# A change to a kernel

A Trainium2 kernel in raw Bass. Each change is traced through the code before it is run; then its result is given, and at the end why.

## The inputs

From the reference program:

~~~python
kernel_name = 'mk_macaron_d2_jaxref_r8_fcd4b0'
~~~

The reference program's inputs, by name, type and shape:

~~~text
L0_attn_x: float32 [16, 256, 128]
L0_attn_Wq: float32 [256, 128]
L0_attn_bq: float32 [256]
L0_attn_Wk: float32 [256, 128]
L0_attn_bk: float32 [256]
L0_attn_Wv: float32 [128, 128]
L0_attn_bv: float32 [128]
L0_attn_Wo: float32 [128, 128]
L0_attn_bo: float32 [128]
L0_attn_head_norm_w: float32 [16, 8]
L0_attn_lq1: float32 [16, 8]
L0_attn_lk1: float32 [16, 8]
L0_attn_lq2: float32 [16, 8]
L0_attn_lk2: float32 [16, 8]
L0_ffn_router_w: float32 [8, 128]
L0_ffn_experts_bias: float32 [8]
L0_ffn_w1: float32 [8, 128, 256]
L0_ffn_w3: float32 [8, 128, 256]
L0_ffn_w2: float32 [8, 256, 128]
L0_ffn_sw1: float32 [1, 128, 256]
L0_ffn_sw3: float32 [1, 128, 256]
L0_ffn_sw2: float32 [1, 256, 128]
L1_attn_q_w: float32 [128, 128]
L1_attn_k_w: float32 [128, 128]
L1_attn_v_w: float32 [128, 128]
L1_attn_o_w: float32 [128, 128]
L1_attn_cs_w1: float32 [32, 128]
L1_attn_cs_b1: float32 [32]
L1_attn_cs_w2: float32 [16, 32]
L1_attn_cs_b2: float32 [16]
L1_attn_decay_params: float32 [16, 8]
L1_ffn_ln_gamma: float32 [128]
L1_ffn_ln_beta: float32 [128]
L1_ffn_fc1_q: int32 [128, 512]
L1_ffn_fc1_scales: float32 [1, 512]
L1_ffn_fc1_bias: float32 [512]
L1_ffn_fc2_q: int32 [512, 128]
L1_ffn_fc2_scales: float32 [4, 128]
L1_ffn_fc2_bias: float32 [128]
~~~

## The kernel

This version passes the check below. Parts that the changes do not touch are left out, as marked.

~~~python
from contextlib import ExitStack
import numpy as np
import concourse.bass as bass
from concourse import mybir
F32 = mybir.dt.float32
F32R = mybir.dt.float32r
F16 = mybir.dt.float16
BF16 = mybir.dt.bfloat16
I32 = mybir.dt.int32
ALU = mybir.AluOpType
ACT = mybir.ActivationFunctionType
AX = mybir.AxisListType
P = 128
# ... lines 14 to 16 left out
REGION = 4096 + 256
PAD = 16
SLOT = 256
SLOTS = 39
ROW = 2 * P + 4
NO_TOKEN = 1 << 20
LAMBDA_INIT = 0.8 - 0.6
# ... lines 24 to 31 left out
    def sem(self, name):
        sem = self.nc.alloc_semaphore(f"{self.prefix}_{name}")
        self.sems.append(sem)
        return sem
    def sb(self, name, shape, dt):
        return self.ctx.enter_context(self.nc.sbuf_tensor(f"{self.prefix}_{name}", shape, dt))
    def ps(self, name, shape, dt):
        return self.ctx.enter_context(self.nc.psum_tensor(f"{self.prefix}_{name}", shape, dt))
def wait_apart(engine, sem, value, made):
    if not isinstance(value, int):
        value = engine.compute_val(value)
        engine.wait_ge(made, 1)
    engine.wait_ge(sem, value)
class Steps:
    def __init__(self, engine, sem, per_round):
        self.engine, self.sem, self.per_round = engine, sem, per_round
    def begin(self, g):
        self.g, self.k = g, 0
    def __call__(self, instruction, apart=None):
        instruction.then_inc(self.sem, 1)
        self.k += 1
        value = self.g * self.per_round + self.k
        if apart is None:
            self.engine.wait_ge(self.sem, value)
        else:
            wait_apart(self.engine, self.sem, value, apart)
    def end(self):
        assert self.k == self.per_round, self.k
class ExpertWeights:
    def __init__(self, nc, ctx, w, tiles):
        self.w = w
        D, E = w["router_T"].shape
        NE, H = E + 1, w["w1"].shape[2]
        NC = H // P
        nm = Names(nc, ctx, "exp")
# ... lines 67 to 74 left out
        self.earlier = nm.sb("earlier", [P, P], F16)
# ... lines 76 to 84 left out
        self.before = nm.sb("before", [P, P], F32)
        self.consts_in = nm.sem("consts_in")
        rows = E * REGION + P * PAD + P
        pairs = 2 * P * tiles
        self.xs = nc.dram_tensor("exp_xs", [rows, ROW], F16, kind="Internal").ap()
# ... lines 90 to 102 left out
def sorted_moe(nc, tag, x, ident, neghalf, made, ew, first_layer, fetched_here, x_in=None, later=None):
# ... lines 104 to 108 left out
    NT = x.shape[1] - TG
    NG = NT // TG
    TB = 2 * TG
    BATCHES = [(0, 1), (1, 2)] + [(g, g + 2) for g in range(2, NG, 2)]
    NB = len(BATCHES)
# ... lines 114 to 126 left out
    with ExitStack() as ctx:
        nm = Names(nc, ctx, tag)
# ... lines 129 to 151 left out
        rows = nm.sb("rows", [P, 2, NT], I32)
# ... lines 153 to 232 left out
        x_added = nm.sem("x_added")
# ... lines 234 to 603 left out
        def _(pe):
# ... lines 605 to 646 left out
            def shared_down(g):
# ... lines 648 to 650 left out
                for t in range(TG):
                    n = 0
                    cols = slice(t * P, (t + 1) * P)
# ... lines 654 to 686 left out
            def expert_down(s):
# ... lines 688 to 691 left out
                for j in range(J):
                    n = 0
                    for c in range(NC):
                        cols = slice(c * SLOT + j * P, c * SLOT + (j + 1) * P)
# ... lines 696 to 735 left out
class LaterWeights:
    def __init__(self, nc, ctx, w):
        self.w = w
        F = w["fc1_q"].shape[1]
        NF, (D, CS) = w["wv_f"].shape[0], w["cs_w1T"].shape
        nm = Names(nc, ctx, "later")
# ... lines 742 to 745 left out
        self.cols = nm.sb("cols", [P, 2 + F // P], F32)
# ... lines 747 to 753 left out
        D, QKV = w["wqkv"].shape
        HD = w["rope_cos"].shape[2]
        self.wqkv = nm.sb("wqkv", [P, QKV], F32)
        self.qkv_bias = nm.sb("qkv_bias", [P, QKV], F32)
        self.diff_wo = nm.sb("diff_wo", [P, P], F32)
        self.wo_bias = nm.sb("wo_bias", [P, P], F32)
        self.head_w = nm.sb("head_w", [P, 1], F32)
        self.rope_cos = nm.sb("rope_cos", [P, 2, HD], F32)
        self.rope_sin = nm.sb("rope_sin", [P, 2, HD], F32)
# ... lines 763 to 792 left out
def dequantized_weights(nc, ctx, later):
    F = later.q1.shape[1]
    NC = F // P
    nm = Names(nc, ctx, "deq")
    q1, q2, s1, s2, cols, bias2 = later.q1, later.q2, later.s1, later.s2, later.cols, later.bias2
# ... lines 798 to 832 left out
def quantized_ffn(nc, tag, x, ident, neghalf, made, w, out_tiles=None, stored=None):
    NC = w["hi1"].shape[1] // P
    NG = x.shape[1] // TG - 1
    with ExitStack() as ctx:
        nm = Names(nc, ctx, tag)
# ... lines 838 to 883 left out
        def _(pool):
# ... lines 885 to 890 left out
            def add_bias(g):
                pool.wait_ge(x_kept, g + 1)
                xs = x[:, g * TG:(g + 1) * TG]
# ... lines 894 to 907 left out
        def _(a):
# ... lines 909 to 913 left out
            def silu(g, c):
# ... lines 915 to 917 left out
                nc.scalar.activation(y[:, g % 2, c], y_ps[:, c], ACT.Silu, bias=w["bias1"][:, c:c + 1]).then_inc(y_ready, 1)
            def keep_x(g):
                a.wait_ge(keep_ready, g + 1)
                a.wait_ge(hn_ready, g + 1)
                for t in range(TG):
                    xt = x[:, g * TG + t]
# ... lines 924 to 935 left out
        def _(dve):
# ... lines 937 to 969 left out
            def low(g):
                dve.wait_ge(hT_hi_ready, g + 1)
                nc.vector.tensor_tensor(hT_lo[:, g % 2], t_ps[:], hT_hi[:, g % 2].bitcast(F32), ALU.subtract).then_inc(hT_ready, 1)
            def add_z(g):
                dve.wait_ge(z_ready, g + 1)
                dve.wait_ge(x_biased, g + 1)
                xs = x[:, g * TG:(g + 1) * TG].rearrange("p t d -> p (t d)")
                nc.vector.scalar_tensor_tensor(xs, z_ps[:, g % 2], 0.25, xs, ALU.mult, ALU.add).then_inc(z_added, 1)
# ... lines 978 to 1002 left out
        def _(pe):
# ... lines 1004 to 1019 left out
            def down(g):
# ... lines 1021 to 1023 left out
                for t in range(TG):
                    cols = slice(t * P, (t + 1) * P)
                    for c in range(NC):
                        last = nc.tensor.matmul(z_ps[:, g % 2, cols], y[:, g % 2, c, cols], w["w2"][:, c], start=(c == 0), stop=(c == NC - 1))
# ... lines 1028 to 1037 left out
def diff_attention(nc, tag, x, ident, neghalf, made, later, ew):
    HEADS, HD = 16, 8
    MAPS = 2 * HEADS
    CH = MAPS // 4
    S = 2 * P
    NB = (x.shape[1] - TG) // 2
    STEPS = 24
    HALF = 12
    LAG = 4
# ... lines 1047 to 1053 stand in the diff
    with ExitStack() as ctx:
        nm = Names(nc, ctx, tag)
        qkv_bias, wo_bias, head_w, lam_in = later.qkv_bias, later.wo_bias, later.head_w, later.lam_in
        rope_cos, rope_sin = later.rope_cos, later.rope_sin
        wqkv_hi = nm.sb("wqkv_hi", [P, QKV], F32R)
        wqkv_lo = nm.sb("wqkv_lo", [P, QKV], F32R)
        wo = nm.sb("wo", [P, P], F32)
# ... lines 1061 to 1067 stand in the diff
        mv = nm.sb("mv", [P, 2, 2], F32)
        var = nm.sb("var", [P, 2], F32)
        rstd = nm.sb("rstd", [P, 2], F32)
# ... lines 1071 to 1077 stand in the diff
        by_sin = nm.sb("by_sin", [P, 2, 2 * MAPS, HD], F32)
        rot = nm.sb("rot", [P, 2, 2 * MAPS, HD], F32)
        q_pack = nm.sb("q_pack", [P, 2, 2, MAPS, PACK], F16)
        k_pack = nm.sb("k_pack", [P, 2, MAPS, PACK], F16)
        qT = nm.sb("qT", [P, 2, CH, S], F16)
        qmT = nm.sb("qmT", [P, 2, CH, S], F16)
        kT = nm.sb("kT", [P, CH, S], F16)
        k_one = nm.sb("k_one", [P, 2, 4, CH, S], F16)
# ... lines 1086 to 1092 stand in the diff
        rms = nm.sb("rms", [P, 2, HEADS], F32)
        on = nm.sb("on", [P, 2, HEADS, HD], F32)
        onT = nm.sb("onT", [P, S], F32)
# ... lines 1096 to 1098 left out
        m_ps = nm.ps("m_ps", [P, 2, 512], F32)
        m16 = [m_ps[:, i].bitcast(F16) for i in range(2)]
# ... lines 1101 to 1104 left out
        packs_ready = nm.sem("packs_ready")
        prepared = nm.sem("prepared")
# ... lines 1107 to 1110 left out
        d_own = nm.sem("d_own")
        var_ready = nm.sem("var_ready")
        rstd_ready = nm.sem("rstd_ready")
        xn_ready = nm.sem("xn_ready")
        xT_in_psum = nm.sem("xT_in_psum")
# ... lines 1116 to 1124 stand in the diff
        pack_lo_q = nm.sem("pack_lo_q")
        packT_in_psum = nm.sem("packT_in_psum")
        packT_ready = nm.sem("packT_ready")
# ... lines 1128 to 1130 left out
        qmT_in_psum = nm.sem("qmT_in_psum")
# ... lines 1132 to 1135 left out
        v_ready = nm.sem("v_ready")
# ... lines 1137 to 1139 left out
        o_weighted = nm.sem("o_weighted")
# ... lines 1141 to 1144 left out
        onT_ready = nm.sem("onT_ready")
        y_in_psum = nm.sem("y_in_psum")
        x_added = nm.sem("x_added")
# ... lines 1148 to 1151 left out
        def below(b, n):
            return isinstance(b, int) and b < n
        def unit(u):
            half, k = divmod(u, HALF)
# ... lines 1156 to 1159 left out
        def _(sp):
            sp.wait_ge(packs_ready, 6)
            def turn(A, B, C, D, par):
                if A is None:
                    return
                if below(A, 2) and A == 1:
                    sp.wait_ge(packs_ready, 7)
                for half in range(2):
                    wait_apart(sp, packT_ready, A * 4 + (4 if half else 1), made)
                    if C is not None:
                        wait_apart(sp, st_ready, C * STEPS + HALF * (half + 1), made)
                    for r in range(4):
                        rows, ch = slice(32 * r, 32 * r + 32), slice(4 * half, 4 * half + 4)
                        sp.dma_start(k_one[rows, par, r, ch], kT[rows, ch]).then_inc(k_one_ready[half], 16)
                if ew and A + 2 < NB:
# ... lines 1175 to 1178 left out
            for half in range(2):
                sp.wait_ge(k_one_ready[half], NB * 64)
        @block.gpsimd
        def _(pool):
# ... lines 1183 to 1185 left out
            def rms_of(b, half, j):
                if j == 0:
# ... lines 1188 to 1193 stand in the diff
            pool.wait_ge(packs_ready, 4)
            nc.gpsimd.memset(v[:, :, :, :, HD:HD + 1].rearrange("p a b c d -> p (a b c) d"), 1.0).then_inc(packs_ready, 1)
            nc.gpsimd.memset(k_pack[:, :, :, 3 * HD:3 * HD + 1].rearrange("p a b c -> p (a b) c"), 1.0).then_inc(packs_ready, 1)
            def turn(A, B, C, D, par):
                for u in range(STEPS):
                    if C is not None:
                        key, m0, n = unit(u)
                        wait_apart(pool, exp_ready, C * STEPS + u + 1, made)
                        pr = prob[:, u % RING].rearrange("p (m q) -> p m q", m=n)[:, :, 0:P]
# ... lines 1203 to 1210 stand in the diff
                                                               q_pack[:, par, j, :, 0:HD], ALU.subtract)
                            last.then_inc(pack_lo_q, 1)
                        if u == 21:
# ... lines 1214 to 1231 stand in the diff
                        rms_of(D, 1, u - 7)
            turns(pool, turn)
        @block.scalar
        def _(a):
            a.wait_ge(lam_summed, 1)
            nc.scalar.activation(lam_exp[:], lam_sum[:], ACT.Exp).then_inc(lam_exped, 1)
            def turn(A, B, C, D, par):
                for u in range(STEPS):
                    if D is not None and u == 3:
                        a.wait_ge(pv_done, (D + 1) * PAIRS)
                        a.wait_ge(o_in_psum, D * 2 + 1)
                        nc.scalar.activation(oT[:, 0], ot_ps[:, 0], ACT.Copy).then_inc(oT_copied, 1)
                    if C is not None:
                        a.wait_ge(st_ready, C * STEPS + u + 1)
                        if not (below(C, 1) and u < RING):
                            a.wait_ge(pv_done, C * PAIRS + (u - RING) // 2 + 1)
                        nc.scalar.activation(prob[:, u % RING], st_ps[:, u % 2], ACT.Exp, scale=SCALE).then_inc(exp_ready, 1)
                        if u == 1:
                            a.wait_ge(qmT_in_psum, C * 2 + 2)
                            nc.scalar.activation(qmT[:, par, :, 0:P], m16[1].rearrange("p (c q) -> p c q", q=P),
                                                 ACT.Copy).then_inc(qmT_ready, 1)
                        if u == 14:
                            a.wait_ge(pv_done, C * PAIRS + PAIRS // 2)
                            if not below(C, 1):
# ... lines 1256 to 1286 stand in the diff
                                    a.wait_ge(k_one_ready[half], A * 64)
                            nc.scalar.activation(kT[:, 0:4], m16[0].rearrange("p (c q) -> p c q", q=S),
                                                 ACT.Copy).then_inc(packT_ready, 1)
                        if u in (20, 21):
                            j = u - 20
                            a.wait_ge(packT_in_psum, A * 4 + 2 + j)
                            nc.scalar.activation(qT[:, par, :, j * P:(j + 1) * P], m16[1 - j].rearrange("p (c q) -> p c q", q=P),
                                                 ACT.Copy).then_inc(packT_ready, 1)
                    if B is not None and u == 22:
                        a.wait_ge(qmT_in_psum, B * 2 + 1)
                        nc.scalar.activation(qmT[:, 1 - par, :, P:], m16[1].rearrange("p (c q) -> p c q", q=P),
                                             ACT.Copy).then_inc(qmT_ready, 1)
                    if A is not None and u == 23:
                        a.wait_ge(packT_in_psum, A * 4 + 4)
                        nc.scalar.activation(kT[:, 4:8], m16[0].rearrange("p (c q) -> p c q", q=S),
                                             ACT.Copy).then_inc(packT_ready, 1)
            turns(a, turn)
        @block.vector
        def _(dve):
# ... lines 1306 to 1312 stand in the diff
                    last = nc.vector.bn_stats(stats[:, j], x[:, b * 2 + j])
                a_step(last, made)
# ... lines 1315 to 1322 left out
            once(nc.vector.tensor_copy(wqkv_hi[:], later.wqkv[:]))
            nc.vector.tensor_reduce(lam_sum[:], lam_in[:, 0:2], op=ALU.add, axis=AX.X).then_inc(lam_summed, 1)
            nc.vector.tensor_tensor(wqkv_lo[:], later.wqkv[:], wqkv_hi[:].bitcast(F32), ALU.subtract)
# ... lines 1326 to 1336 stand in the diff
                if i == 0:
                    dve.wait_ge(fetched, A * 16)
                else:
                    dve.wait_ge(fetch_added, A * 4 - 2)
                for t in range(2):
                    n = A * 2 + 2 + t
                    nc.vector.scalar_tensor_tensor(x[:, n], yg[:, t, i], ew.gate[:, i, n:n + 1], x[:, n],
                                                   ALU.mult, ALU.add).then_inc(fetch_added, 1)
            def maxima(B, u, par):
                dve.wait_ge(s_ready, B * STEPS + u + 1)
                j, m0, n = (1, 2 * u, 2) if u < 16 else (0, 4 * (u - 16), 4)
                nc.vector.tensor_reduce(q_pack[:, par, j, m0:m0 + n, 3 * HD], s_ps[:, u % 2].rearrange("p (m k) -> p m k", m=n),
# ... lines 1349 to 1371 stand in the diff
                        dve.wait_ge(pv_done, (D + 1) * PAIRS if u == 3 else C * PAIRS + PAIRS // 2)
                        if u == 3:
                            dve.wait_ge(o_in_psum, D * 2 + 1)
                        elif not below(C, 1):
                            dve.wait_ge(o_in_psum, C * 2)
                        nc.vector.tensor_copy(oT[:, 1], ot_ps[:, 1]).then_inc(oT_copied, 1)
# ... lines 1378 to 1385 stand in the diff
                        if u == 20:
                            statistics(A + 1)
                        if u == 0:
                            dve.wait_ge(rstd_ready, A + 1)
                            for j in range(2):
                                last = nc.vector.tensor_scalar(xn[:, j], x[:, A * 2 + j], mv[:, j, 0:1], rstd[:, j:j + 1],
                                                               ALU.subtract, ALU.mult)
                            last.then_inc(xn_ready, 1)
                        if u == 3:
                            dve.wait_ge(xT_hi_ready, A + 1)
# ... lines 1396 to 1425 stand in the diff
                                                               k_pack[:, j, :, 0:HD], ALU.subtract)
                            last.then_inc(pack_lo, 1)
                    if D is not None:
                        if u == 6:
# ... lines 1430 to 1454 stand in the diff
            def scores(B, u, par):
                if not (below(B, 1) and u < 2):
                    pe.wait_ge(max_ready, B * STEPS + u - 1)
                if u == 0:
                    pe.wait_ge(packT_ready, B * 4 + 3)
                    pe.wait_ge(k_one_ready[0], B * 64 + 64)
                if u == 8:
                    pe.wait_ge(k_one_ready[1], B * 64 + 64)
# ... lines 1463 to 1491 left out
            def values(b, pair, par):
                u = 2 * pair
                pe.wait_ge(prob_ready, b * STEPS + u + 2)
                if u == 0:
                    pe.wait_ge(v_ready, b + 1)
# ... lines 1497 to 1501 left out
                for part in ((1,) if key else (1, 0)):
                    for w in (u, u + 1):
                        _, m0, n = unit(w)
                        pr = prob[:, w % RING].rearrange("p (m q) -> p m q", m=n)
                        for i in range(n):
                            c, r = divmod((m0 + i) % 16, 4)
                            col = (c % 2) * S + part * P
                            src = pr[:, i, 0:P] if key else pr[:, i, part * P:(part + 1) * P]
                            last = nc.tensor.matmul(ot_ps[32 * r:32 * r + 32, c // 2, col:col + P],
                                                    v[:, par, key, (m0 + i) // 2], src,
                                                    start=bool(key) and c % 2 == 0, stop=not key, skip_group_check=True)
                last.then_inc(pv_done, 1)
            def turn(A, B, C, D, par):
                for u in range(STEPS):
                    if B is not None:
                        scores(B, u, 1 - par)
                    if C is not None:
                        if u == 0:
                            pe.wait_ge(max_ready, (C + 1) * STEPS)
                            pe.wait_ge(qmT_ready, C * 2 + 1)
                            for c in range(CH):
                                last = nc.tensor.transpose(m16[1][:, c * P:(c + 1) * P],
                                                           q_pack[:, par, 0, 4 * c:4 * c + 4].rearrange("p m e -> p (m e)"), ident_h[:])
                            last.then_inc(qmT_in_psum, 1)
                        scores_T(C, u, par)
                    if u % 2 == 0 and u >= LAG and C is not None:
# ... lines 1528 to 1541 stand in the diff
                            if A is not None:
                                pe.wait_ge(xT_ready, A + 1)
                            if C is not None:
                                pe.wait_ge(qmT_ready, C * 2 + 2)
                            pe.wait_ge(o_weighted, D * 2 + 1)
# ... lines 1547 to 1555 stand in the diff
                                                           oT[:, c // 2, (c % 2) * S + j * P:(c % 2) * S + (j + 1) * P], ident[:])
                        last.then_inc(o_in_psum, 1)
                    if u in (7, 10) and A is not None:
# ... lines 1559 to 1593 stand in the diff
                            for j in range(2):
                                last = nc.tensor.transpose(m16[0][:, c * S + j * P:c * S + (j + 1) * P],
                                                           k_pack[:, j, 4 * (h4 + c):4 * (h4 + c) + 4].rearrange("p m e -> p (m e)"), ident_h[:])
                        last.then_inc(packT_in_psum, 1)
# ... lines 1598 to 1604 stand in the diff
                                                       q_pack[:, par, j, 4 * c:4 * c + 4].rearrange("p m e -> p (m e)"), ident_h[:])
                        last.then_inc(packT_in_psum, 1)
                    if B is not None and u == 21:
                        pe.wait_ge(max_ready, B * STEPS + 16)
                        if A is not None:
                            pe.wait_ge(packT_ready, A * 4 + 2)
                        elif C is not None:
                            pe.wait_ge(o_weighted, C * 2 + 1)
                        for c in range(CH):
                            last = nc.tensor.transpose(m16[1][:, c * P:(c + 1) * P],
                                                       q_pack[:, 1 - par, 1, 4 * c:4 * c + 4].rearrange("p m e -> p (m e)"), ident_h[:])
                        last.then_inc(qmT_in_psum, 1)
            turns(pe, turn)
def linear_attention(nc, tag, x, ident, neghalf, made, later):
# ... lines 1619 to 1621 left out
    S = 2 * P
# ... lines 1623 to 1627 left out
    with ExitStack() as ctx:
        nm = Names(nc, ctx, tag)
        w_in, c_in, wo, cs2, b1, rows = later.lin_w, later.lin_c, later.lin_wo, later.lin_cs2, later.lin_b1, later.lin_rows
# ... lines 1631 to 1660 left out
        prepared = nm.sem("prepared")
# ... lines 1662 to 1681 left out
        v_ready = nm.sem("v_ready")
# ... lines 1683 to 1685 left out
        x_added = nm.sem("x_added")
# ... lines 1687 to 1720 left out
        def _(a):
            a.wait_ge(later.lin_in, later.LIN_LOADS)
            nc.scalar.activation(tbase[:], rows[:, 1:2], ACT.Tanh, scale=0.5).then_inc(base_ready, 1)
# ... lines 1724 to 1731 left out
            def high(g, b):
                a.wait_ge(xT_in_psum, g + 1)
                nc.scalar.activation(xT_hi[:, b], tkq_ps[:], ACT.Copy).then_inc(xT_hi_ready, 1)
# ... lines 1735 to 1737 left out
            def decay(g, b):
# ... lines 1739 to 1744 left out
                nc.scalar.activation(inside, th[:].rearrange("p (s t) -> p s t", t=S)[:, :, 1:], ACT.Identity,
                                     bias=lam_shift[:, 0:1], scale=lam_scale[:, 0:1]).then_inc(lam_raw, 1)
# ... lines 1747 to 1780 left out
        def _(dve):
            once = Steps(dve, once_own, 0)
# ... lines 1783 to 1838 left out
            def add_out(g, b):
                dve.wait_ge(y_used, (g + 1) * NF)
                xs = x[:, bass.ds(g * TG, TG)].rearrange("p t d -> p (t d)")
# ... lines 1842 to 1925 left out
def build(nc, phases, x_d, const, ins, out_d):
    T = x_d.shape[0] * x_d.shape[1] // P
    with ExitStack() as ctx:
        nm = Names(nc, ctx, "all")
# ... lines 1930 to 1933 left out
        made = nm.sem("made")
# ... lines 1935 to 2002 left out
    half = a["L0_attn_head_norm_w"].shape[1] // 2
    freq = (1.0 / np.float32(10000.0) ** (np.arange(half, dtype=np.float32) / np.float32(half))).astype(np.float32)
    angle = np.arange(2 * P, dtype=np.float32)[:, None] * freq[None]
    cos, sin = np.cos(angle), np.sin(angle)
# ... lines 2007 to 2038 left out
~~~

## The check

Each version is built for the chip and then run in the instruction-level simulator with its race detector on. The run must end, and the outputs must be finite and agree with the reference within bounds. A version can fail by a data race, a semaphore race, a deadlock, NaN or inf, wrong values, a read of memory that it has not written, or a refusal by the build. The simulator fills memory that was never written with NaN and refuses most reads of bytes that still belong to an earlier tile.

## Change 1, to the kernel above

~~~diff
--- before.py
+++ after.py
@@ -1047,7 +1047,9 @@
     RING = 6
     PAIRS = STEPS // 2
     QKV = 3 * MAPS * HD - MAPS * HD // 2
-    W2 = QKV // 2
+    QK = MAPS * HD
+    PARTS = ((0, QK), (QK, QKV))
+    LO = 32
     SCALE = HD ** -0.5
     PACK = 32
     RMS_EPS = 1e-6
@@ -1061,7 +1063,7 @@
         ident_bf = nm.sb("ident_bf", [P, P], BF16)
         ident_h = nm.sb("ident_h", [P, P], F16)
         mask = nm.sb("mask", [P, 4, P], BF16)
-        branch = nm.sb("branch", [P, HEADS, 2], F32)
+        branch = nm.sb("branch", [P, HEADS], F32)
         lam_sum = nm.sb("lam_sum", [P, 2, HEADS], F32)
         lam_exp = nm.sb("lam_exp", [P, 2, HEADS], F32)
         stats = nm.sb("stats", [P, 2, 6], F32)
@@ -1071,7 +1073,9 @@
         xn = nm.sb("xn", [P, 2, P], F32)
         xT_hi = nm.sb("xT_hi", [P, S], F32R)
         xT_lo = nm.sb("xT_lo", [P, S], F32R)
-        qk = nm.sb("qk", [P, 2, 2 * MAPS, HD], F32)
+        bias_rows = nm.sb("bias_rows", [2 * LO, QKV], F32R)
+        wo_rows = nm.sb("wo_rows", [2 * LO, P], F32R)
+        two_ones = nm.sb("two_ones", [2 * LO, P], F32R)
         v_new = nm.sb("v_new", [P, 2, HEADS, HD], F32)
         v = nm.sb("v", [P, 2, 2, HEADS, PACK], F32)
         by_cos = nm.sb("by_cos", [P, 2, 2 * MAPS, HD], F32)
@@ -1086,7 +1090,7 @@
         prob = nm.sb("prob", [P, RING, 512], F32)
         oT = nm.sb("oT", [P, 2, 512], F32)
         inv = nm.sb("inv", [P, 2, MAPS // 2], F32)
-        weighted = nm.sb("weighted", [P, 2, MAPS, HD], F32)
+        weighted = nm.sb("weighted", [P, 2, 2, HEADS // 2, 2, HD], F32)
         o = nm.sb("o", [P, 2, HEADS, HD], F32)
         osq = nm.sb("osq", [P, 2, HEADS, HD], F32)
         ms = nm.sb("ms", [P, 2, HEADS], F32)
@@ -1116,9 +1120,8 @@
         xT_hi_ready = nm.sem("xT_hi_ready")
         xT_ready = nm.sem("xT_ready")
         qkv_in_psum = nm.sem("qkv_in_psum")
-        qkv_ready = nm.sem("qkv_ready")
-        cos_ready = nm.sem("cos_ready")
-        sin_ready = nm.sem("sin_ready")
+        rope_taken = nm.sem("rope_taken")
+        v_taken = nm.sem("v_taken")
         rot_ready = nm.sem("rot_ready")
         pack_hi = nm.sem("pack_hi")
         pack_lo = nm.sem("pack_lo")
@@ -1188,6 +1191,12 @@
                     pool.wait_ge(ms_ready, b * 2 + half + 1)
                 heads = slice(8 * half, 8 * half + 8)
                 nc.gpsimd.tensor_tensor(rms[:, j, heads], ms[:, j, heads], neghalf[:, 0:8], ALU.pow).then_inc(rms_ready, 1)
+            def keep_v(b, par):
+                new = v_new[:].rearrange("p j h d -> p (j h) d")
+                to = v[:, par].rearrange("p j h w -> p (j h) w")
+                nc.gpsimd.tensor_copy(to[:, :, HD + 1:2 * HD + 1], new)
+                nc.gpsimd.tensor_tensor(v[:, par, :, :, 0:HD], v_new[:],
+                                        branch[:].unsqueeze(1).unsqueeze(3).broadcast_to([P, 2, HEADS, HD]), ALU.mult).then_inc(v_ready, 1)
             scale_of(0)
             nc.gpsimd.memset(v[:], 0.0).then_inc(packs_ready, 1)
             nc.gpsimd.memset(k_one[:, 0].bitcast(F32), 0.0).then_inc(packs_ready, 1)
@@ -1203,8 +1212,8 @@
                         nc.gpsimd.affine_select(out=pr, in_=pr, compare_op=ALU.is_ge, fill=0.0, base=0,
                                                 pattern=[[0, n], [1, P]], channel_multiplier=-1).then_inc(prob_ready, 1)
                     if A is not None:
-                        if u == 15:
-                            wait_apart(pool, pack_hi, A * 4 + 2, made)
+                        if u == 14:
+                            wait_apart(pool, pack_hi, A * 4 + 4, made)
                             nc.gpsimd.memset(q_pack[:, par, :, :, 3 * HD], 0.0)
                             for j in range(2):
                                 last = nc.gpsimd.tensor_tensor(q_pack[:, par, j, :, HD:2 * HD], rot[:, j, 0:MAPS],
@@ -1214,18 +1223,19 @@
                             scale_of(A + 1)
                         if u in (9, 12):
                             j = (u - 9) // 3
-                            pool.wait_ge(qkv_ready, A * 2 + j + 1)
-                            nc.gpsimd.tensor_tensor(by_cos[:, j], qk[:, j],
-                                                    rope_cos[:, j].unsqueeze(1).broadcast_to([P, 2 * MAPS, HD]),
-                                                    ALU.mult).then_inc(cos_ready, 1)
+                            pool.wait_ge(rope_taken, A * 2 + j + 1)
+                            if not below(A, 1):
+                                pool.wait_ge(pack_lo, A)
+                            nc.gpsimd.tensor_tensor(rot[:, j], by_cos[:, j], by_sin[:, j], ALU.add).then_inc(rot_ready, 1)
                     if below(A, 1) and u == STEPS - 1:
                         nc.gpsimd.memset(k_one[:, 1].bitcast(F32), 0.0).then_inc(packs_ready, 1)
                     if B is not None and u == 4:
                         if D is not None:
                             wait_apart(pool, pv_done, (D + 1) * PAIRS, made)
-                        wait_apart(pool, qkv_ready, B * 2 + 2, made)
-                        nc.gpsimd.tensor_copy(v[:, 1 - par, :, :, 0:HD].rearrange("p j h d -> p (j h) d"),
-                                              v_new[:].rearrange("p j h d -> p (j h) d")).then_inc(v_ready, 1)
+                        if below(B, 1):
+                            pool.wait_ge(prepared, 1)
+                        wait_apart(pool, v_taken, B * 2 + 2, made)
+                        keep_v(B, 1 - par)
                     if D is not None and u in (1, 2):
                         rms_of(D, 0, u - 1)
                     if D is not None and u in (7, 8):
@@ -1256,31 +1266,36 @@
                                 a.wait_ge(o_in_psum, C * 2)
                             nc.scalar.activation(oT[:, 0], ot_ps[:, 0], ACT.Copy).then_inc(oT_copied, 1)
                     if D is not None:
-                        if u == 13:
+                        if u == 14:
                             a.wait_ge(onT_in_psum, D + 1)
                             nc.scalar.activation(onT[:], m_ps[:, 0, 0:S], ACT.Copy).then_inc(onT_ready, 1)
                     if A is not None:
-                        if u == 3:
+                        if u == 2:
                             a.wait_ge(xT_in_psum, A + 1)
                             nc.scalar.activation(xT_hi[:], m_ps[:, 0, 0:S], ACT.Copy).then_inc(xT_hi_ready, 1)
-                        if u == 14:
-                            a.wait_ge(rot_ready, A + 1)
-                            if below(A, 1):
-                                a.wait_ge(packs_ready, 6)
-                            if C is not None:
-                                a.wait_ge(qmT_in_psum, C * 2 + 2)
-                            for j in range(2):
-                                src = rot[:, j, 0:MAPS].unsqueeze(2).broadcast_to([P, MAPS, 2, HD])
-                                dst = q_pack[:, par, j].rearrange("p m (r d) -> p m r d", d=2 * HD)[:, :, :, 0:HD]
-                                nc.scalar.activation(dst, src, ACT.Copy).then_inc(pack_hi, 1)
-                        if u == 15:
-                            if not below(A, 1):
-                                a.wait_ge(packT_in_psum, A * 4)
-                            for j in range(2):
-                                src = rot[:, j, MAPS:].unsqueeze(2).broadcast_to([P, MAPS, 2, HD])
-                                dst = k_pack[:, j, :, 0:2 * HD].rearrange("p m (r d) -> p m r d", d=HD)
-                                nc.scalar.activation(dst, src, ACT.Copy).then_inc(pack_hi, 1)
-                        if u == 19:
+                        if u in (9, 12):
+                            j = (u - 9) // 3
+                            a.wait_ge(rope_taken, A * 2 + j + 1)
+                            if B is not None:
+                                a.wait_ge(v_ready, B + 1)
+                            nc.scalar.activation(v_new[:, j].rearrange("p h d -> p (h d)"), m_ps[:, 1, QK:QKV - QK], ACT.Copy).then_inc(v_taken, 1)
+                        if u in (12, 13):
+                            j = u - 12
+                            a.wait_ge(rot_ready, A * 2 + j + 1)
+                            if j == 0:
+                                if below(A, 1):
+                                    a.wait_ge(packs_ready, 6)
+                                else:
+                                    a.wait_ge(packT_in_psum, A * 4)
+                                if C is not None:
+                                    a.wait_ge(qmT_in_psum, C * 2 + 2)
+                            src = rot[:, j, 0:MAPS].unsqueeze(2).broadcast_to([P, MAPS, 2, HD])
+                            dst = q_pack[:, par, j].rearrange("p m (r d) -> p m r d", d=2 * HD)[:, :, :, 0:HD]
+                            nc.scalar.activation(dst, src, ACT.Copy).then_inc(pack_hi, 1)
+                            src = rot[:, j, MAPS:].unsqueeze(2).broadcast_to([P, MAPS, 2, HD])
+                            dst = k_pack[:, j, :, 0:2 * HD].rearrange("p m (r d) -> p m r d", d=HD)
+                            nc.scalar.activation(dst, src, ACT.Copy).then_inc(pack_hi, 1)
+                        if u == 16:
                             a.wait_ge(packT_in_psum, A * 4 + 1)
                             if not below(A, 1):
                                 for half in range(2):
@@ -1306,7 +1321,7 @@
             once = Steps(dve, once_own, 0)
             once.begin(0)
             a_step = Steps(dve, a_own, 2)
-            d_step = Steps(dve, d_own, 10)
+            d_step = Steps(dve, d_own, 8)
             def statistics(b):
                 a_step.begin(b)
                 for j in range(2):
@@ -1326,11 +1341,16 @@
             nc.vector.tensor_scalar(wo[:], later.diff_wo[:], head_w[:, 0:1], 1.0 - LAMBDA_INIT, ALU.mult, ALU.mult)
             nc.vector.tensor_copy(ident_bf[:], ident[:])
             nc.vector.tensor_copy(ident_h[:], ident[:])
-            nc.vector.memset(branch[:, :, 0], 1.0)
+            once(nc.vector.memset(two_ones[:].bitcast(F32), 0.0))
+            nc.vector.memset(two_ones[0:1].bitcast(F32), 1.0)
+            nc.vector.memset(two_ones[LO:LO + 1].bitcast(F32), 1.0)
+            for rows, bias in ((bias_rows, qkv_bias), (wo_rows, wo_bias)):
+                once(nc.vector.tensor_copy(rows[:], bias[0:2 * LO]))
+                nc.vector.tensor_tensor(rows[LO:2 * LO], bias[LO:2 * LO], rows[LO:2 * LO].bitcast(F32), ALU.subtract)
             nc.vector.tensor_copy(mask[:], later.causal[:].unsqueeze(1).broadcast_to([P, 4, P]))
             dve.wait_ge(lam_exped, 1)
-            once(nc.vector.tensor_tensor(branch[:, :, 1], lam_exp[:, 1], lam_exp[:, 0], ALU.subtract))
-            nc.vector.tensor_scalar(branch[:, :, 1], branch[:, :, 1], -LAMBDA_INIT, None, ALU.add).then_inc(prepared, 1)
+            once(nc.vector.tensor_tensor(branch[:], lam_exp[:, 1], lam_exp[:, 0], ALU.subtract))
+            nc.vector.tensor_scalar(branch[:], branch[:], -LAMBDA_INIT, None, ALU.add).then_inc(prepared, 1)
             nc.vector.memset(q_pack[:].bitcast(F32), 0.0).then_inc(packs_ready, 1)
             nc.vector.memset(k_pack[:].bitcast(F32), 0.0).then_inc(packs_ready, 1)
             def add_fetched(A, i):
@@ -1349,23 +1369,36 @@
                                         op=ALU.max, axis=AX.X, negate=True).then_inc(max_ready, 1)
             def weigh(b, half):
                 d_step.begin(b)
-                d_step.k = 5 * half
+                d_step.k = 4 * half
                 dve.wait_ge(o_in_psum, b * 2 + half + 1)
-                om = m_ps[:].rearrange("p j (m d) -> p j m d", d=PACK)
-                d_step(nc.vector.reciprocal(inv[:], om[:, :, :, HD]))
-                br = branch[:, 8 * half:8 * half + 8].rearrange("p h r -> p (h r)").unsqueeze(1).broadcast_to([P, 2, 16])
-                d_step(nc.vector.tensor_tensor(inv[:], inv[:], br, ALU.mult))
-                nc.vector.tensor_tensor(weighted[:, :, 16 * half:16 * half + 16], om[:, :, :, 0:HD],
-                                        inv[:].unsqueeze(3).broadcast_to([P, 2, 16, HD]), ALU.mult).then_inc(o_weighted, 1)
+                d_step(nc.vector.reciprocal(inv[:], m_ps[:].rearrange("p j (m w) -> p j m w", w=PACK)[:, :, :, HD]))
+                cols = m_ps[:].rearrange("p j (h w) -> p (j h) w", w=2 * PACK)[:, :, HD + 1:2 * PACK - HD - 1]
+                om = cols.rearrange("p a (r c) -> p a r c", r=2)[:, :, :, 0:HD]
+                nc.vector.tensor_tensor(weighted[:, half].rearrange("p j h r d -> p (j h) r d"), om,
+                                        inv[:].rearrange("p j (h r) -> p (j h) r", r=2).unsqueeze(3).broadcast_to([P, HEADS, 2, HD]),
+                                        ALU.mult).then_inc(o_weighted, 1)
             def combine(b, half):
                 dve.wait_ge(o_weighted, b * 2 + half + 1)
                 heads = slice(8 * half, 8 * half + 8)
-                both = weighted[:, :, 16 * half:16 * half + 16].rearrange("p j (h r) d -> p j h r d", r=2)
+                both = weighted[:, half]
                 om, sq = o[:, :, heads], osq[:, :, heads]
                 d_step(nc.vector.tensor_tensor(om, both[:, :, :, 0], both[:, :, :, 1], ALU.add))
                 d_step(nc.vector.tensor_tensor(sq, om, om, ALU.mult))
                 d_step(nc.vector.tensor_reduce(ms[:, :, heads], sq, op=ALU.add, axis=AX.X))
                 nc.vector.tensor_scalar(ms[:, :, heads], ms[:, :, heads], 1.0 / HD, RMS_EPS, ALU.mult, ALU.add).then_inc(ms_ready, 1)
+            def rotate(A, j):
+                hf = HD // 2
+                if not below(A, 1):
+                    dve.wait_ge(rot_ready, A * 2)
+                dve.wait_ge(qkv_in_psum, A * 2 + j + 1)
+                qk = m_ps[:, :, 0:QK].rearrange("p b (m d) -> p b m d", d=HD)
+                cos = by_cos[:, j].rearrange("p (b m) d -> p b m d", b=2)
+                sin = by_sin[:, j].rearrange("p (b m) d -> p b m d", b=2)
+                nc.vector.tensor_tensor(cos, qk, rope_cos[:, j].unsqueeze(1).unsqueeze(1).broadcast_to([P, 2, MAPS, HD]), ALU.mult)
+                for lo, hi in ((0, hf), (hf, 0)):
+                    last = nc.vector.tensor_tensor(sin[:, :, :, lo:lo + hf], qk[:, :, :, hi:hi + hf],
+                                                   rope_sin[:, j, lo:lo + hf].unsqueeze(1).unsqueeze(1).broadcast_to([P, 2, MAPS, hf]), ALU.mult)
+                last.then_inc(rope_taken, 1)
             def turn(A, B, C, D, par):
                 for u in range(STEPS):
                     if (u == 3 and D is not None) or (u == 15 and C is not None):
@@ -1378,8 +1411,8 @@
                     if B is not None:
                         maxima(B, u, 1 - par)
                     if ew and A is not None:
-                        if u in (9, 14) and 1 <= A < NB - 1:
-                            add_fetched(A, (u - 9) // 5)
+                        if u in (13, 14) and 1 <= A < NB - 1:
+                            add_fetched(A, u - 13)
                         if u == 20 and 1 <= A < NB - 1:
                             dve.wait_ge(fetch_added, A * 4)
                     if A is not None:
@@ -1396,30 +1429,8 @@
                             nc.vector.tensor_tensor(xT_lo[:], m_ps[:, 0, 0:S], xT_hi[:].bitcast(F32),
                                                     ALU.subtract).then_inc(xT_ready, 1)
                         if u in (8, 11):
-                            j = (u - 8) // 3
-                            dve.wait_ge(qkv_in_psum, A * 2 + j + 1)
-                            if B is not None:
-                                dve.wait_ge(v_ready, B + 1)
-                            flat = qk[:, j].rearrange("p m d -> p (m d)")
-                            nc.vector.tensor_tensor(flat[:, 0:W2], m_ps[:, 0, 0:W2], qkv_bias[:, 0:W2], ALU.add)
-                            nc.vector.tensor_tensor(flat[:, W2:512], m_ps[:, 1, 0:512 - W2], qkv_bias[:, W2:512], ALU.add)
-                            nc.vector.tensor_tensor(v_new[:, j].rearrange("p h d -> p (h d)"), m_ps[:, 1, 512 - W2:W2],
-                                                    qkv_bias[:, 512:], ALU.add).then_inc(qkv_ready, 1)
-                        if u == 12:
-                            dve.wait_ge(qkv_ready, A * 2 + 2)
-                            hf = HD // 2
-                            for lo, hi in ((0, hf), (hf, 0)):
-                                last = nc.vector.tensor_tensor(by_sin[:, :, :, lo:lo + hf], qk[:, :, :, hi:hi + hf],
-                                                               rope_sin[:, :, lo:lo + hf].unsqueeze(2).broadcast_to([P, 2, 2 * MAPS, hf]),
-                                                               ALU.mult)
-                            last.then_inc(sin_ready, 1)
-                        if u == 13:
-                            dve.wait_ge(sin_ready, A + 1)
-                            dve.wait_ge(cos_ready, A * 2 + 2)
-                            flat = "p j m d -> p (j m d)"
-                            nc.vector.tensor_tensor(rot[:].rearrange(flat), by_cos[:].rearrange(flat), by_sin[:].rearrange(flat),
-                                                    ALU.add).then_inc(rot_ready, 1)
-                        if u == 16:
+                            rotate(A, (u - 8) // 3)
+                        if u == 15:
                             dve.wait_ge(pack_hi, A * 4 + 4)
                             for j in range(2):
                                 last = nc.vector.tensor_tensor(k_pack[:, j, :, 2 * HD:3 * HD], rot[:, j, MAPS:],
@@ -1430,25 +1441,22 @@
                             weigh(D, 1)
                             combine(D, 1)
                             d_step.end()
-                        if u == 10:
+                        if u == 12:
                             dve.wait_ge(rms_ready, D * 4 + 4)
                             nc.vector.tensor_tensor(on[:].rearrange("p j h d -> p (j h) d"), o[:].rearrange("p j h d -> p (j h) d"),
                                                     rms[:].rearrange("p j h -> p (j h)").unsqueeze(2).broadcast_to([P, 2 * HEADS, HD]),
                                                     ALU.mult).then_inc(on_ready, 1)
-                        if u == 15:
+                        if u == 16:
                             dve.wait_ge(y_in_psum, D + 1)
                             xs = x[:, bass.ds(D * 2, 2)]
                             nc.vector.tensor_tensor(xs, xs, m_ps[:, 1, 0:S].rearrange("p (j d) -> p j d", d=P),
                                                     ALU.add).then_inc(x_added, 1)
-                            dve.wait_ge(x_added, D * 2 + 1)
-                            nc.vector.tensor_tensor(xs, xs, wo_bias[:].unsqueeze(1).broadcast_to([P, 2, P]),
-                                                    ALU.add).then_inc(x_added, 1)
-                    if C is not None and u == 17:
+                    if C is not None and u == 18:
                         weigh(C, 0)
-                    if C is not None and u == 18:
+                    if C is not None and u == 19:
                         combine(C, 0)
             turns(dve, turn)
-            dve.wait_ge(x_added, 2 * NB)
+            dve.wait_ge(x_added, NB)
         @block.tensor
         def _(pe):
             pe.wait_ge(prepared, 1)
@@ -1528,14 +1536,14 @@
                         values(C, (u - LAG) // 2, par)
                     if u % 2 == 0 and u < LAG and D is not None:
                         values(D, (STEPS - LAG + u) // 2, 1 - par)
-                    if u == 2 and A is not None:
+                    if u == 1 and A is not None:
                         pe.wait_ge(xn_ready, A + 1)
                         if not below(A, 1):
                             pe.wait_ge(packT_ready, A * 4)
                         for j in range(2):
                             last = nc.tensor.transpose(m_ps[:, 0, j * P:(j + 1) * P], xn[:, j], ident[:])
                         last.then_inc(xT_in_psum, 1)
-                    if (u == 5 and D is not None) or (u == 16 and C is not None):
+                    if (u == 5 and D is not None) or (u == 17 and C is not None):
                         b, half = (D, 1) if u == 5 else (C, 0)
                         pe.wait_ge(oT_copied, (b * 2 + half + 1) * 2)
                         if u == 5:
@@ -1547,9 +1555,12 @@
                         else:
                             if D is not None:
                                 pe.wait_ge(onT_ready, D + 1)
-                                pe.wait_ge(x_added, D * 2 + 1)
+                                pe.wait_ge(x_added, D + 1)
                             elif A is not None:
-                                pe.wait_ge(qkv_ready, A * 2 + 2)
+                                pe.wait_ge(rope_taken, A * 2 + 2)
+                                pe.wait_ge(v_taken, A * 2 + 2)
+                            if A is not None:
+                                pe.wait_ge(packT_ready, A * 4 + 1)
                         for j in range(2):
                             for c in range(4):
                                 last = nc.tensor.transpose(m_ps[:, j, c * P:(c + 1) * P],
@@ -1559,35 +1570,41 @@
                         j = (u - 7) // 3
                         pe.wait_ge(xT_ready, A + 1)
                         if j == 1:
-                            pe.wait_ge(qkv_ready, A * 2 + 1)
+                            pe.wait_ge(rope_taken, A * 2 + 1)
+                            pe.wait_ge(v_taken, A * 2 + 1)
                         else:
                             if C is not None:
                                 pe.wait_ge(qmT_ready, C * 2 + 2)
                             if D is not None:
                                 pe.wait_ge(o_weighted, D * 2 + 2)
-                        for part in range(2):
+                        for part, (lo, hi) in enumerate(PARTS):
+                            out = m_ps[:, part, 0:hi - lo]
+                            nc.tensor.matmul(out, two_ones[:], bias_rows[:, lo:hi], start=True, stop=False)
                             for i, (xt, wt) in enumerate(((xT_hi, wqkv_hi), (xT_hi, wqkv_lo), (xT_lo, wqkv_hi))):
-                                last = nc.tensor.matmul(m_ps[:, part, 0:W2], xt[:, j * P:(j + 1) * P],
-                                                        wt[:, part * W2:(part + 1) * W2], start=(i == 0), stop=(i == 2))
+                                last = nc.tensor.matmul(out, xt[:, j * P:(j + 1) * P], wt[:, lo:hi], start=False, stop=(i == 2))
                         last.then_inc(qkv_in_psum, 1)
-                    if u == 12 and D is not None:
+                    if u == 13 and D is not None:
                         pe.wait_ge(on_ready, D + 1)
                         if A is not None:
-                            pe.wait_ge(qkv_ready, A * 2 + 2)
+                            pe.wait_ge(rope_taken, A * 2 + 2)
                         for j in range(2):
                             last = nc.tensor.transpose(m_ps[:, 0, j * P:(j + 1) * P], on[:, j].rearrange("p h d -> p (h d)"), ident[:])
                         last.then_inc(onT_in_psum, 1)
-                    if u == 14 and D is not None:
+                    if u == 15 and D is not None:
                         pe.wait_ge(onT_ready, D + 1)
+                        if A is not None:
+                            pe.wait_ge(v_taken, A * 2 + 2)
                         for j in range(2):
-                            last = nc.tensor.matmul(m_ps[:, 1, j * P:(j + 1) * P], onT[:, j * P:(j + 1) * P], wo[:], start=True, stop=True)
+                            out = m_ps[:, 1, j * P:(j + 1) * P]
+                            nc.tensor.matmul(out, two_ones[:], wo_rows[:], start=True, stop=False)
+                            last = nc.tensor.matmul(out, onT[:, j * P:(j + 1) * P], wo[:], start=False, stop=True)
                         last.then_inc(y_in_psum, 1)
-                    if A is not None and u in (18, 22):
-                        h4 = 0 if u == 18 else 4
-                        if u == 18:
+                    if A is not None and u in (16, 22):
+                        h4 = 0 if u == 16 else 4
+                        if u == 16:
                             pe.wait_ge(pack_lo, A + 1)
-                            if C is not None:
-                                pe.wait_ge(o_weighted, C * 2 + 1)
+                            if D is not None:
+                                pe.wait_ge(onT_ready, D + 1)
                         else:
                             pe.wait_ge(packT_ready, A * 4 + 3)
                         for c in range(4):
@@ -1598,7 +1615,9 @@
                     if A is not None and u in (19, 20):
                         j = u - 19
                         pe.wait_ge(pack_lo_q, A + 1)
-                        if j == 1:
+                        if C is not None:
+                            pe.wait_ge(o_weighted, C * 2 + 1)
+                        elif j == 1:
                             pe.wait_ge(packT_ready, A * 4 + 1)
                         for c in range(CH):
                             last = nc.tensor.transpose(m16[1 - j][:, c * P:(c + 1) * P],
~~~

### Trace

1. Hunks in order.
- Constants: `QK` = 256, `QKV` = 640, `PARTS` = ((0,256),(256,640)), `LO` = 32.
- `branch` shrinks to [P,16]. `qk` goes. New F32R tiles `bias_rows`, `wo_rows`, `two_ones` have 64 partitions. `weighted` is reshaped.
- Semaphores `rope_taken` and `v_taken` replace three others.
- Pool: `keep_v` writes `v`; the low pack of q moves to u=14; `rot` is added at u=9,12.
- ScalarE: copies `v_new` out of bank `m_ps[:, 1]` at u=9,12; packs at u=12,13; kT copy at u=16.
- VectorE: preamble for the bias rows, `d_step` 8 a round, new `weigh` and `rotate`, one `x_added` a block.
- TensorE: bias matmuls; steps move to u=1,13,15,16,17.

2. Preamble on VectorE. The zero memset of `two_ones` is wrapped in `once`, so the two memsets of 1.0 follow a wait. Each hi copy is wrapped in `once` before the subtract reads `rows[LO:2 * LO]`. Both inputs of that subtract start at partition 32, one quadrant. TensorE reads all three after `pe.wait_ge(prepared, 1)`, whose increment comes later on VectorE, behind a further `once` wait. That `qkv_bias` has landed depends on lines 1315 to 1322, left out.

3. F32R operands. Are they produced legally? `bias_rows` is written by `tensor_copy` and `tensor_tensor` with an F32R output. `two_ones` is written only through `.bitcast(F32)` memsets and then read as an F32R stationary operand. The Trainium skill does not say whether the build demands an F32R-typed producer. The values 0.0 and 1.0 are exact either way. The question stays open as a possible refusal. A second open point: `matmul(out, two_ones[:], wo_rows[:], start=True)` in F32R, K=64, shares a group with the F32 matmul on `onT`, `wo`. Both write fp32 to the same columns of one bank.

4. Accumulation. Part 0 writes 256 columns of bank 0, part 1 writes 384 columns of bank 1; both are under 512. Each group starts with `start=True`. At u=15, j=1's start clears bits in bank 1 after j=0's group has ended, so only bits are lost, not data. Values: row 0 gives hi, row 32 gives bias − hi, other rows are multiplied by 0 and hold finite copies of the broadcast bias.

5. Layout. Bank 0 columns 0:256 hold q, bank 1 columns 0:256 hold k, bank 1 columns `QK:QKV - QK` = 256:384 hold v, 128 = 16×8. `rotate` reads `m_ps[:, :, 0:QK]` as (b, m, d), matching `by_cos` maps 0:32 q and 32:64 k. One PSUM input per instruction.

6. Bank 1 readers. ScalarE at u=9 waits `rope_taken >= A*2+1`, raised by the last `rotate` instruction, so the two engines are apart. TensorE at u=10 waits `rope_taken` and `v_taken >= A*2+1` before rewriting. At u=13 it writes bank 0 after `rope_taken >= A*2+2`; at u=15 it writes bank 1 after `v_taken >= A*2+2`.

7. `by_cos`, `by_sin`, `rot`. Pool at A=0 waits `rope_taken >= 1`, then 2. `rotate` for A=1 waits `rot_ready >= 2`, both adds of A=0 done. Can pool overwrite `rot` of block A−1 early? VectorE's read is closed by `pack_lo >= A`. That increment follows `pack_hi >= (A-1)*4+4`, which covers ScalarE's four reads. Pool's own u=14 read raised `pack_lo_q`; TensorE waited on it at u=19 before the next `qkv_in_psum`, then `rope_taken`. Closed through that chain.

8. `pack_hi` counts. Order is now q0, k0, q1, k1. Pool needs q1 and waits `A*4+4`; VectorE waits the same. Both cover their reads. `k_pack` is rewritten after `packT_in_psum >= A*4`, the fourth increment of the block before, at u=22.

9. `v_new` and `v`. ScalarE writes `v_new[:, j]` after `v_ready >= B+1`, raised by the second `keep_v` instruction. The first, the `tensor_copy`, carries no increment; it also reads `v_new` and writes `v` columns 9:17. GPSIMD's queue is a strict FIFO per core, and the second instruction completes only when all cores finish it. The two writes touch disjoint columns, 9:17 and 0:8. `keep_v` reads after `v_taken >= B*2+2`, and `branch` after `prepared >= 1`. The ones at column 8 stay untouched.

10. `weigh`. Each head spans 64 columns, two maps of 32. The slice 9:55 is 46 wide, so r=2 gives c=23. r=0 starts at 9: unscaled v of map 0. r=1 starts at 32: columns 0:8 of map 1, v times `branch`. `inv` order (j, h, r) matches the old (j, m). The dims p, 16, 2, 8 fit. Result equals the old weighting. Steps: `weigh` 1 and `combine` 3 per half, 4+4 = 8, and `d_step.k = 4 * half` ends at 8.

11. Bank 0 from u=13 to u=20. TensorE u=13 writes `on` transposes; ScalarE reads at u=14. TensorE u=16 writes `m16[0]` after `onT_ready >= D+1`. With D None, `pack_lo` follows `rot_ready`, `rope_taken`, so `rotate` has finished. ScalarE reads at u=16, raising `packT_ready` to A*4+1. TensorE u=17 waits that value, then writes both banks. TensorE u=19 and u=20 wait `o_weighted >= C*2+1`. At u=20 the kT copy is covered by the u=17 wait; with C None the `elif j == 1` keeps it.

12. Bank 1 from u=15 to u=19. VectorE reads y at u=16, `x_added` = D+1; TensorE u=17 waits it. At u=19 with C None and A = 0 or 1, is bank 1 free of ScalarE's `v_new` read at u=12? `pack_lo_q` follows `pack_hi >= A*4+4`, raised by later ScalarE instructions on the same FIFO queue. With C set and D None, the `elif` waits `v_taken`. At u=1 the transpose into bank 0 waits `packT_ready >= A*4`, the u=23 copy.

13. Cycles. ScalarE u=14 issues its exp first, then with C set waits `pv_done >= C*12+6`; pair 5 runs at TensorE u=14 and needs `prob_ready` for unit 11 only. TensorE u=13 needs `on_ready` from VectorE u=12, which needs pool u=8. Pool u=9 waits `rope_taken` from VectorE u=8, which needs TensorE u=7. ScalarE u=12 waits `rot_ready` from pool u=9; u=13 from pool u=12. TensorE u=16 waits `pack_lo` from VectorE u=15, which needs `oT` (pair 5), `s_ready` of u=15 and `pack_hi`; all earlier. TensorE u=17 needs VectorE u=16 and ScalarE u=16, which need TensorE u=15,16. ScalarE u=16 waits `k_one_ready >= A*64`; for that the sync queue needs `packT_ready` and `st_ready` of the previous turn. ScalarE u=9 needs `v_ready` from pool u=4, which needs `pv_done` from TensorE u=2. No cycle closes. The final `x_added >= NB` matches one increment a block.

14. Weighing. No race, deadlock or value fault follows from the printed lines. The riskiest new access is ScalarE's read of bank 1 beside `rotate`, closed by `a.wait_ge(rope_taken, A * 2 + j + 1)`. The remaining risks are a refusal over the F32-typed writes of `two_ones` and the uncounted copy in `keep_v`. The forecast is a pass, with real doubt from step 3.

Verdict before the run: it passes the check (chance of passing: 57 in 100).

### Result

The version passed the check.

## Why change 1 passed

A near version failed with a data race:

~~~text
PsumBankConflict: PSUM bank conflict (core 0): Activation READ(diff_m_ps) and the earlier DVE READ(diff_m_ps) both use PSUM bank 7, partitions 0-31, and nothing orders them: the earlier instruction is DVE instruction #506 and engine Activation is only synchronized with DVE instructions through #503.
Prior Instruction I-10127 : DVE TensorTensor out=[dt.float32@diff_by_sin_set+4:[[1024, 128], [8, 64], [1, 4]]] in=[dt.float32@diff_m_ps_set:[[1024, 128], [512, 2], [8, 32], [1, 4]], dt.float32@later_rope_sin_set+4:[[16, 128], [0, 2], [0, 32], [1, 4]]] op=AluOpType.mult  update:S[diff_rope_taken]++1
[cut]
~~~

From that version to this one (the hunks that bear on the fault; 10 others are left out):

~~~diff
--- before.py
+++ after.py
@@ -1274,7 +1274,7 @@
                             a.wait_ge(xT_in_psum, A + 1)
                             nc.scalar.activation(xT_hi[:], m_ps[:, 0, 0:S], ACT.Copy).then_inc(xT_hi_ready, 1)
-                        if u in (9, 11):
-                            j = (u - 9) // 2
-                            a.wait_ge(qkv_in_psum, A * 2 + j + 1)
+                        if u in (9, 12):
+                            j = (u - 9) // 3
+                            a.wait_ge(rope_taken, A * 2 + j + 1)
                             if B is not None:
                                 a.wait_ge(v_ready, B + 1)
~~~

The new copy of v out of PSUM is the place most open to a fault. ScalarE reads `m_ps[:, 1, QK:QKV - QK]`, columns 256:384, while `rotate` on VectorE reads `m_ps[:, :, 0:QK]`, columns 0:256 of both banks. The bytes are disjoint and both accesses are reads. The Trainium skill, page "PSUM — Partial Sum Buffer", states the deciding rule: two engines on one bank and quadrant at once collide, read against read and at disjoint columns too. The message agrees.

The near version had `a.wait_ge(qkv_in_psum, A * 2 + j + 1)` before the copy. `rotate` waits on the same value, so TensorE released both readers together. The message names the earlier instruction: a DVE TensorTensor into `diff_by_sin_set+4` that updates `diff_rope_taken`, the last instruction of `rotate`, number #506, while Activation was synchronized only through #503. The Activation instruction is cut from the message; it is likely the `v_new` copy.

This version has `a.wait_ge(rope_taken, A * 2 + j + 1)`. That increment sits on the last `rotate` instruction, so the copy starts after VectorE has left the bank, and after TensorE's write through `qkv_in_psum`. TensorE rewrites the bank at u=10 only after `rope_taken` and `v_taken` reach `A * 2 + 1`. The passing kernel needed no such wait: VectorE alone read the projection. Behaviour on the chip: not run.

The trace in hindsight. Step 6 decided it: ScalarE's read of bank 1 waits on `rope_taken`, the line the near version lacks, and step 14 named it as the riskiest access. One detail of step 4 is false: of the rows multiplied by 0, rows 33 to 63 hold bias − hi and not copies of the bias, which changes no value. The result settles both doubts of step 3 for this build: `two_ones` written through F32 views and the group mixing F32R and F32 matmuls were accepted. The uncounted `tensor_copy` in `keep_v` (step 9) raised no race in the simulator; on the chip it is not run. Step 2 rested on left-out lines for the arrival of `qkv_bias`. Step 4 assumed the bias tiles are broadcast over partitions and step 9 took column 8 as the ones column from the printed memset; step 13 rested on left-out lines: `turns`, the rest of `unit` and `scores_T`.

To carry over. When a change gives one PSUM bank and quadrant a second reader on another engine, check that one reader is ordered after the other's last read, for example by a wait on a semaphore raised by it, directly or through a chain; a shared wait on the matmul's semaphore alone leaves them unordered, even on disjoint columns.
